# Pacing of the layer-1 neighbour-row gathers on the GPSIMD queue

A Trainium2 kernel in raw Bass, reviewed for correctness before it was run.

## The reference

~~~python
import numpy as np
import jax
import jax.numpy as jnp
def _softmax(x, axis=-1):
    return jax.nn.softmax(x, axis=axis)
def _gelu(x):
    return jax.nn.gelu(x, approximate=True)
def _silu(x):
    return jax.nn.silu(x)
def _sigmoid(x):
    return jax.nn.sigmoid(x)
def _layernorm(x, axis=-1, eps=1e-05):
    m = jnp.mean(x, axis=axis, keepdims=True)
    v = jnp.var(x, axis=axis, keepdims=True)
    return (x - m) / jnp.sqrt(v + eps)
def _scatter_add(tgt, idx, src, axis=0):
    return tgt.at[idx].add(src)
def _segment_sum(src, seg, n):
    return jax.ops.segment_sum(src, seg, n)
kernel_name = 'mk_gnn_resnorm_d2_gnn_r8_81a827'
def setup_inputs(seed: int=0):
    np.random.seed(seed)
    _w = jnp.asarray
    def _rec_inputs():
        import jax
        import jax.numpy as jnp
        _gk = jax.random.key(seed)
        x = -0.000202 + 1 * jax.random.normal(jax.random.fold_in(_gk, 1), (6250, 128), jnp.float32)
        src = jax.random.randint(jax.random.fold_in(_gk, 2), (100000,), 0, 6250, jnp.int32)
        dst = jax.random.randint(jax.random.fold_in(_gk, 3), (100000,), 0, 6250, jnp.int32)
        _o = jnp.argsort(dst, stable=True)
        src = src[_o]
        dst = dst[_o]
        edge_attr_128 = -8.62073e-06 + 0.999901 * jax.random.normal(jax.random.fold_in(_gk, 12), (100000, 128), jnp.float32)
        edge_type_100 = jax.random.randint(jax.random.fold_in(_gk, 14), (100000,), 0, 100, jnp.int32)
        return (x, src, dst, edge_attr_128, edge_type_100)
    x, src, dst, edge_attr_128, edge_type_100 = _rec_inputs()
    def _L0_gnn_setup():
        import jax, jax.numpy as jnp
        import numpy as np
        N_NODES, N_EDGES = (6250, 31250)
        IN_FEAT, OUT_FEAT, NUM_RELS, NUM_HEADS = (128, 128, 100, 4)
        key = jax.random.key(seed)
        ks = jax.random.split(key, 7)
        h = jax.random.normal(ks[0], (N_NODES, OUT_FEAT), dtype=jnp.float32)
        e = jax.random.normal(ks[1], (N_EDGES, IN_FEAT), dtype=jnp.float32)
        fc_w = jax.random.normal(ks[2], (NUM_HEADS * OUT_FEAT, IN_FEAT), dtype=jnp.float32) * 0.05
        attn = jax.random.normal(ks[3], (NUM_RELS, NUM_HEADS, OUT_FEAT), dtype=jnp.float32) * 0.05
        rel = jax.random.randint(ks[4], (N_EDGES,), 0, NUM_RELS, dtype=jnp.int64)
        src = jax.random.randint(ks[5], (N_EDGES,), 0, N_NODES, dtype=jnp.int64)
        dst = jax.random.randint(ks[6], (N_EDGES,), 0, N_NODES, dtype=jnp.int64)
        return {'h': h, 'e': e, 'fc_w': fc_w, 'attn': attn, 'rel': rel, 'src': src, 'dst': dst}
    _L0_gnn_all = _L0_gnn_setup()
    _L0_gnn_in = {k: v for k, v in _L0_gnn_all.items() if k in ('fc_w', 'attn')}
    del _L0_gnn_all
    def _L1_gnn_setup():
        import jax, jax.numpy as jnp
        import numpy as np
        N_NODES = 6250
        N_EDGES = 200000
        D = 128
        NEG_SLOPE = 0.01
        key = jax.random.key(seed)
        ks = jax.random.split(key, 8)
        features = jax.random.normal(ks[0], (N_NODES, D), dtype=jnp.float32)
        edge_index = jax.random.randint(ks[1], (2, N_EDGES), 0, N_NODES, dtype=jnp.int64)
        W = jax.random.normal(ks[2], (D, D), dtype=jnp.float32) * (1.0 / np.sqrt(D))
        b = jax.random.normal(ks[3], (D,), dtype=jnp.float32) * 0.01
        a1_w = jax.random.normal(ks[4], (D,), dtype=jnp.float32) * (1.0 / np.sqrt(D))
        a1_b = jax.random.normal(ks[5], (1,), dtype=jnp.float32) * 0.01
        a2_w = jax.random.normal(ks[6], (D,), dtype=jnp.float32) * (1.0 / np.sqrt(D))
        a2_b = jax.random.normal(ks[7], (1,), dtype=jnp.float32) * 0.01
        return {'features': features, 'edge_index': edge_index, 'W': W, 'b': b, 'a1_w': a1_w, 'a1_b': a1_b, 'a2_w': a2_w, 'a2_b': a2_b}
    _L1_gnn_all = _L1_gnn_setup()
    _L1_gnn_in = {k: v for k, v in _L1_gnn_all.items() if k in ('W', 'b', 'a1_w', 'a1_b', 'a2_w', 'a2_b')}
    del _L1_gnn_all
    return {'x': x, 'src': src, 'dst': dst, 'edge_attr_128': edge_attr_128, 'edge_type_100': edge_type_100, 'L0_gnn_fc_w': _L0_gnn_in['fc_w'], 'L0_gnn_attn': _L0_gnn_in['attn'], 'L1_gnn_W': _L1_gnn_in['W'], 'L1_gnn_b': _L1_gnn_in['b'], 'L1_gnn_a1_w': _L1_gnn_in['a1_w'], 'L1_gnn_a1_b': _L1_gnn_in['a1_b'], 'L1_gnn_a2_w': _L1_gnn_in['a2_w'], 'L1_gnn_a2_b': _L1_gnn_in['a2_b']}
def reference(x, src, dst, edge_attr_128, edge_type_100, L0_gnn_fc_w, L0_gnn_attn, L1_gnn_W, L1_gnn_b, L1_gnn_a1_w, L1_gnn_a1_b, L1_gnn_a2_w, L1_gnn_a2_b):
    import jax
    import jax.numpy as jnp
    def _L0_gnn_ref(h, e, fc_w, attn, rel, src, dst):
        import jax, jax.numpy as jnp
        import numpy as np
        N_NODES, N_EDGES = (6250, 31250)
        IN_FEAT, OUT_FEAT, NUM_RELS, NUM_HEADS = (128, 128, 100, 4)
        num_heads, out_feat = (attn.shape[1], attn.shape[2])
        f = (e @ fc_w.T).reshape(-1, num_heads, out_feat)
        w = attn[rel]
        feat = jnp.sum(jax.nn.leaky_relu(w * f, negative_slope=0.2), axis=1)
        msg = h[src] + feat
        return jax.ops.segment_sum(msg, dst, num_segments=h.shape[0])
    def _L1_gnn_ref(features, edge_index, W, b, a1_w, a1_b, a2_w, a2_b):
        import jax, jax.numpy as jnp
        import numpy as np
        N_NODES = 6250
        N_EDGES = 200000
        D = 128
        NEG_SLOPE = 0.01
        n = features.shape[0]
        h = features @ W.T + b
        s1 = h @ a1_w + a1_b[0]
        s2 = h @ a2_w + a2_b[0]
        src = edge_index[0]
        dst = edge_index[1]
        e = s1[src] + s2[dst]
        e = jnp.where(e >= 0, e, NEG_SLOPE * e)
        m = jax.ops.segment_max(e, src, num_segments=n)
        ex = jnp.exp(e - m[src])
        denom = jax.ops.segment_sum(ex, src, num_segments=n)
        att = ex / denom[src]
        out = jax.ops.segment_sum(att[:, None] * h[dst], src, num_segments=n)
        return out
    edge_index = jnp.stack([src, dst])
    x = _layernorm(x + _L0_gnn_ref(x, edge_attr_128, L0_gnn_fc_w, L0_gnn_attn, edge_type_100, src, dst), axis=-1)
    x = _layernorm(x + _L1_gnn_ref(x, edge_index, L1_gnn_W, L1_gnn_b, L1_gnn_a1_w, L1_gnn_a1_b, L1_gnn_a2_w, L1_gnn_a2_b), axis=-1)
    return x
_drawn_inputs = setup_inputs
def setup_inputs(seed=0):
    import zlib
    import numpy as np
    out = dict(_drawn_inputs(seed))
    spreads = {}
    factors = {'L1_gnn_b': 5.977}
    for name, (base, spread) in spreads.items():
        noise = np.random.default_rng([zlib.crc32(name.encode()), seed]).standard_normal(out[name].shape)
        drawn = base * np.exp(spread * noise) if base else spread * noise
        out[name] = jnp.asarray(drawn.astype(out[name].dtype))
    for name, factor in factors.items():
        out[name] = (out[name] * factor).astype(out[name].dtype)
    return out
~~~

## The kernel before

This version passed the check below.

Parts that the change does not touch are left out, as marked.

~~~python
from contextlib import ExitStack
import concourse.bass as bass
from concourse import mybir
ALU = mybir.AluOpType
ACT = mybir.ActivationFunctionType
AX = mybir.AxisListType
F32 = mybir.dt.float32
BF16 = mybir.dt.bfloat16
I32 = mybir.dt.int32
U16 = mybir.dt.uint16
F16 = mybir.dt.float16
P = 128
N = 6250
E = 100000
NP = P * -(-N // P)
BN = 122
BMUL, BSHIFT = 2149, 18
NS = -(-N // BN)
NX = NS * BN
NLAST = N - (NS - 1) * BN
PMAIN = 112
CHUNKS = [(q, min(q + 8, NS)) for q in range(0, NS, 8)]
HC = 4
HCHUNKS = NS // HC
TG = 4
GE = TG * P
G0 = 4 * -(-E // (4 * GE))
EP = G0 * GE
T0 = G0 * TG
HALF = T0 // 2
# ... lines 31 to 33 left out
W = 64
NREL, NH = 100, 4
D4 = NH * P
SLOTS = 4
S1 = 8
LAG = 5
AHEAD = 5
D1 = 4
HROW = P + 2
HX = P + 3
OROW = P + 1
BIG = 1.0e30
SLOPE0, SLOPE1, EPS = 0.2, 0.01, 1e-5
J = 32
PARTS3 = 3
RSLOTS = 4
RLAG = 3
CH = -(-T1 // P)
TS = CH * P * P
TRASH = 2 * TS
MAX_PASSES = max(-(-NP // W), GE // J)
PASS_IN = 16 * TG * G0 // SLOTS
PASS_SC = 16 * G0 // SLOTS
def build(nc, x, x_t, e, src_pg, dst_pg, dst_g, rel_g, fcT, attn, WT, Wn, b, a1, a1b, a2, a2b, out):
    with ExitStack() as ctx:
        def sb(name, shape, dt=F32):
            return ctx.enter_context(nc.sbuf_tensor(name, shape, dt))
        def sem(name):
            return ctx.enter_context(nc.semaphore(name))
        def sems(name, n):
            return [sem(f"{name}{i}") for i in range(n)]
        base_dram = nc.dram_tensor("base_dram", (2, G0), I32).ap()
        table = nc.dram_tensor("sorted_edges", (TRASH + NS * J, 1), F32).ap()
        h_dram = nc.dram_tensor("h_rows", (NX, HROW), F32).ap()
        loc_dram = nc.dram_tensor("sorted_sources", (TS // GE, GE), BF16).ap()
# ... lines 69 to 198 left out
        s1_parts = msg_flat[:, TG * HROW:TG * HROW + 2 * G1].bitcast(BF16)[:, 0:G1 * PARTS3].rearrange(
            "p (g c) -> p g c", c=PARTS3)
        before = accT[0:NS, 2 * GE:2 * GE + T0]
        before_v = before.rearrange("b (g u) -> b g u", u=TG)
        cum_v = cum.rearrange("b (g u) -> b g u", u=TG)
        bk_b = e_sb[:, 0, :, :].rearrange("p u k -> p (u k)").bitcast(BF16)[:, 0:T0]
        off = e_sb[:, 1, :, :].rearrange("p u k -> p (u k)").bitcast(F16)[:, 0:T0]
        one_row = xg[0:NS, :, :, :].rearrange("p s u k -> p (s u k)")[:, 0:T0]
        FP = [ctx.enter_context(nc.psum_tensor(f"FP{i}", [P, 2, 512], F32)) for i in range(2)]
        WP = [ctx.enter_context(nc.psum_tensor(f"WP{i}", [P, 512], F32)) for i in range(2)]
# ... lines 209 to 213 left out
        EPS_T = ctx.enter_context(nc.psum_tensor("EP", [P, 512], F32))
        AP_ = ctx.enter_context(nc.psum_tensor("AP", [P, 512], F32))
# ... lines 216 to 283 left out
        pass_sems = (*e_in, *rel_in, pk_ready, rel_absd, rel_ready, f_done, w_done,
                     w_copied, z_done, y_done, hs_done, msg_ready, doh_ready, agg_done, acc_done,
                     boh_ready, joh_ready, x_added, r_done, r_copied)
        pass_end = sem("pass_end")
        meet_turn = sem("meet_turn")
        pass_go = sem("pass_go")
        win_step = sem("win_step")
        n_tr = sem("n_tr")
        m_stat = sem("m_stat")
        m_var = sem("m_var")
        m_std = sem("m_std")
        m_inv = sem("m_inv")
        m_rs = sem("m_rs")
        t_cast = sem("t_cast")
        s_ssf = sem("s_ssf")
        pool_step = sem("pool_step")
        n_var = sem("n_var")
        n_std = sem("n_std")
        n_x1 = sem("n_x1")
        n_h = sem("n_h")
        n_hb = sem("n_hb")
        s_srt = sem("s_srt")
        h_out = sem("h_out")
        h_small = sem("h_small")
        out_small = sem("out_small")
        n_s1t = sem("n_s1t")
        n_s1c = sem("n_s1c")
        n_s1g = sem("n_s1g")
        l1_ready = sem("l1_ready")
        old_ready = sem("old_ready")
        raw_ready = sem("raw_ready")
        top_ready = sem("top_ready")
        rest_ready = sem("rest_ready")
        edge_summed = sem("edge_summed")
        edge_sloped = sem("edge_sloped")
        g_in = sems("g_in", S1)
        i1_ready = sem("i1_ready")
        s1_ready = sem("s1_ready")
        s_loc = sem("s_loc")
        loc_out = sem("loc_out")
        loc_in = sems("loc_in", RSLOTS)
        s_dec = sem("s_dec")
        rows_done = sem("rows_done")
        mT_ready = sem("mT_ready")
        pen_ready = sem("pen_ready")
        v_done = sem("v_done")
        m_ready = sem("m_ready")
        decay_ready = sem("decay_ready")
        sm_done = sem("sm_done")
        ed_ready = sem("ed_ready")
        pr_ready = sem("pr_ready")
        sm_read = sem("sm_read")
        spots_ready = sem("spots_ready")
        h_scaled = sem("h_scaled")
        o_done = sem("o_done")
        st_ready = sem("st_ready")
        s_out = sem("s_out")
        NLOADS = 14
        def pass_count(eng):
            eng.wait_ge(s_passes, 1)
            return eng.value_load(passes[0:1, 0:1], min_val=1, max_val=MAX_PASSES)
        def group_count(eng):
            eng.wait_ge(s_count, 1)
            return eng.value_load(more_groups[0:1, 0:1], min_val=0, max_val=G1 - G1_LEAST)
        def meet(eng, p):
            eng.sem_inc(pass_end, 1)
            eng.wait_ge(pass_go, p + 1)
            eng.sem_inc(meet_turn, 1)
        block = ctx.enter_context(nc.Block())
        @block.sync
        def _(sp):
            sp.dma_start(src_i[:, :], src_pg).then_inc(s_load, 16)
            sp.dma_start(dst_win[:, :, :], dst_g.rearrange("(p j k) -> p j k", j=2, k=GE)).then_inc(s_load, 16)
            sp.dma_start(dst_i[:, :], dst_pg).then_inc(s_load, 16)
            sp.dma_start(fc_sb[:, :], fcT).then_inc(s_load, 16)
            sp.dma_start(at_f[:, :], attn).then_inc(s_load, 16)
            sp.dma_start(wt_sb[:, 0:P], WT).then_inc(s_load, 16)
            sp.dma_start(w_out[:, :], Wn).then_inc(s_load, 16)
            for rep, row in ((b_rep[:, 0:P], b), (a_rep[:, 0, :], a2), (a_rep[:, 1, :], a1)):
                sp.dma_start(rep, row.rearrange("(o k) -> o k", o=1).to_broadcast([P, P])).then_inc(s_load, 16)
            for j, (col, bias) in enumerate(((a2, a2b), (a1, a1b))):
                sp.dma_start(a_col[:, j:j + 1], col.rearrange("(k o) -> k o", o=1)).then_inc(s_load, 16)
                sp.dma_start(ab_rep[:, j:j + 1],
                             bias.rearrange("(o k) -> o k", o=1).to_broadcast([P, 1])).then_inc(s_load, 16)
            sp.wait_ge(s_basef, 1)
            sp.dma_start(base_dram.rearrange("c (p j) -> p c j", j=2), bas_f[:, :, :]).then_inc(s_basew, 16)
            sp.wait_ge(s_basew, 16)
            sp.dma_start(win_rep[:, :, :].rearrange("p c g -> p (c g)"),
                         base_dram.rearrange("(o c) g -> o (c g)", o=1).to_broadcast([P, 2 * G0])
                         ).then_inc(s_baser, 16)
            sp.wait_ge(s_fillm, 1)
            sp.dma_start(table[0:TRASH, :].rearrange("(c p r) k -> p c (r k)", p=P, r=D4),
                         zero.rearrange("p (o r) -> p o r", o=1).to_broadcast([P, TRASH // (P * D4), D4])
                         ).then_inc(s_filled, 16)
            sp.wait_ge(acc_free, 1)
            sp.dma_start(accT[:, 0:N], x_t).then_inc(xt_in, 16)
            sp.wait_ge(s_pk, 1)
            def group(g, k, lead):
                if not lead:
                    sp.wait_ge(f_done, 2 * (g - SLOTS + 1))
                sp.dma_start(e_sb[:, k % SLOTS, :, :],
                             e[bass.ds(g * P, P), :].rearrange("p (u k) -> p u k", u=TG)).then_inc(e_in[k % SLOTS], 16)
                if k >= 2 or not lead:
                    sp.wait_ge(rel_absd, g - 1)
                sp.dma_start(rel_sb[:, k % 2, :],
                             rel_g[bass.ds(g, 1), :].to_broadcast([NREL, GE])).then_inc(rel_in[k % 2], 16)
            with sp.Fori(0, pass_count(sp)) as p:
                for k in range(SLOTS):
                    group(k, k, True)
                for g in range(SLOTS, G0):
                    group(g, g % SLOTS, False)
                for k in range(SLOTS):
                    sp.wait_ge(sc_in[k], PASS_SC * (p + 1))
                    sp.sem_inc(sp_turn, 1)
                sp.wait_ge(pass_end, 4)
                for signal in (*pass_sems, pass_end):
                    sp.sem_clear(signal)
                sp.sem_inc(pass_go, 1)
            for side_of in range(2):
                sp.dma_start(tab[:, side_of, :].rearrange("p (c r) -> p c r", r=P),
                             table[side_of * TS:(side_of + 1) * TS, :].rearrange("(c p r) k -> p c (r k)", p=P, r=P)
                             ).then_inc(s_srt, 16)
            def sources(g, k, lead):
                if not lead:
                    sp.wait_ge(mT_ready, g - RSLOTS + 1)
                sp.dma_start(loc_row[:, k % RSLOTS, :],
                             loc_dram[bass.ds(g, 1), :].to_broadcast([P, GE])).then_inc(loc_in[k % RSLOTS], 16)
            for c in range(HCHUNKS):
                sp.wait_ge(n_hb, HC * (c + 1))
                sp.dma_start(h_dram.rearrange("(b p) k -> p b k", p=BN)[0:PMAIN, HC * c:HC * (c + 1), :],
                             h_sb[0:PMAIN, HC * c:HC * (c + 1), 0:HROW]).then_inc(h_out, 16)
                if c == HCHUNKS // 2:
                    sp.wait_ge(s_loc, 1)
                    sp.dma_start(loc_dram.rearrange("g (u r) -> (g u) r", r=P).rearrange("(c p) r -> p c r", p=P),
                                 loc_b.rearrange("p (c r) -> p c r", r=P)).then_inc(loc_out, 16)
            sp.wait_ge(loc_out, 16)
            for k in range(RSLOTS):
                sources(k, k, True)
            more = group_count(sp)
            for g in range(RSLOTS, G1_LEAST - S1):
                sources(g, g % S1, False)
            with sp.Fori(G1_LEAST - S1, sp.snap(more + (G1_LEAST - S1 + 1)), S1) as i:
                for k in range(S1):
                    sources(i + k, k, False)
            sp.wait_ge(h_out, 16 * HCHUNKS)
            sp.wait_ge(h_small, 16 * HCHUNKS)
            for q0, q1 in CHUNKS:
                full = min(q1, NS - 1)
                sp.wait_ge(fin_act, q1 // 2)
                sp.wait_ge(fin_dve, q1 // 2)
                sp.dma_start(out[q0 * BN:full * BN, :].rearrange("(b p) k -> p b k", p=BN)[0:PMAIN, :, :],
                             xn[0:PMAIN, q0:full, :]).then_inc(s_out, 16)
            sp.dma_start(out[(NS - 1) * BN:N, :], xn[0:NLAST, NS - 1, :]).then_inc(s_out, 16)
            sp.wait_ge(s_out, 16 * (len(CHUNKS) + 1))
        @block.gpsimd
        def _(pool):
            pool.iota(iota_i[:, :], pattern=[[1, 2 * P]], base=0, channel_multiplier=0).then_inc(s_iota, 1)
            pool.iota(iota_ci[:, :], pattern=[[0, 1]], base=0, channel_multiplier=1).then_inc(s_iota, 1)
            pool.wait_ge(s_filled, 16)
            def group(g, k, lead):
                pool.wait_ge(pk_ready, g + 1)
                if not lead:
                    pool.wait_ge(x_added, g - SLOTS + 1)
                pool.sem_inc(pool_turn, 1)
                for u in range(TG):
                    pool.indirect_dma_start(xg[:, k, u, 0:P], None, x[:, :], bass.IndirectOffsetOnAxis(
                        ap=pks[:, k, u:u + 1], axis=0)).then_inc(xg_in[k], 16)
            def scatter(g, k, lead):
                pool.wait_ge(r_copied, 2 * g + 2)
                if k:
                    pool.wait_ge(sc_in[k - 1], PASS_SC * p + 16 + (g - k) * 4)
                elif not lead:
                    pool.wait_ge(sc_in[SLOTS - 1], PASS_SC * p + g * 4)
                pool.sem_inc(pool_turn, 1)
                pool.indirect_dma_start(table[:, :], bass.IndirectOffsetOnAxis(ap=ridx[:, k:k + 1], axis=0),
                                        runs[:, k, :], None).then_inc(sc_in[k], 16)
            with pool.Fori(0, pass_count(pool)) as p:
                for k in range(SLOTS):
                    group(k, k, True)
                    if k >= RLAG:
                        scatter(k - RLAG, k - RLAG, True)
                for g in range(SLOTS, G0):
                    group(g, g % SLOTS, False)
                    scatter(g - RLAG, (g - RLAG) % SLOTS, False)
                for j in range(RLAG, 0, -1):
                    scatter(G0 - j, SLOTS - j, False)
                for k in range(SLOTS):
                    pool.wait_ge(xg_in[k], PASS_IN * (p + 1))
                meet(pool, p)
            pool.memset(o_all, 0.0).then_inc(o_zero, 1)
            for c in range(HCHUNKS):
                pool.wait_ge(n_hb, HC * (c + 1))
                pool.dma_start(h_dram.rearrange("(b p) k -> p b k", p=BN)[PMAIN:BN, HC * c:HC * (c + 1), :],
                               h_sb[PMAIN:BN, HC * c:HC * (c + 1), 0:HROW]).then_inc(h_small, 16)
            pool.wait_ge(h_out, 16 * HCHUNKS)
            pool.wait_ge(h_small, 16 * HCHUNKS)
            def group1(g, k, lead):
                pool.wait_ge(i1_ready, g + 1)
                if not lead:
                    pool.wait_ge(o_done, g - S1 + 1)
                pool.sem_inc(pool_turn, 1)
                for u in range(TG):
                    pool.indirect_dma_start(hg[k][:, u, :], None, h_dram[:, :], bass.IndirectOffsetOnAxis(
                        ap=idx1[:, k, u:u + 1], axis=0)).then_inc(g_in[k], 16)
            more = group_count(pool)
            for k in range(S1):
                group1(k, k, True)
            for g in range(S1, G1_LEAST - S1):
                group1(g, g % S1, False)
            with pool.Fori(G1_LEAST - S1, pool.snap(more + (G1_LEAST - S1 + 1)), S1) as i:
                for k in range(S1):
                    group1(i + k, k, False)
            for q0, q1 in CHUNKS:
                full = min(q1, NS - 1)
                pool.wait_ge(fin_act, q1 // 2)
                pool.wait_ge(fin_dve, q1 // 2)
                pool.dma_start(out[q0 * BN:full * BN, :].rearrange("(b p) k -> p b k", p=BN)[PMAIN:BN, :, :],
                               xn[PMAIN:BN, q0:full, :]).then_inc(out_small, 16)
            pool.wait_ge(out_small, 16 * len(CHUNKS))
        @block.scalar
        def _(act):
            act.wait_ge(s_const, 2)
            act.wait_ge(s_pk, 1)
            def numbers(g, k, lead):
                if not lead:
                    act.wait_ge(xg_in[k], PASS_IN * p + 16 * TG + (g - k - SLOTS) * 16)
                nc.scalar.activation(pks[:, k, :], pk[:, bass.ds(g, 1), :].rearrange("p o k -> p (o k)"),
                                     ACT.Copy).then_inc(pk_ready, 1)
            def relation(g, k, lead):
                act.wait_ge(rel_in[k % 2], 16 + (g - k % 2) * 8)
                if not (lead and k == 0):
                    act.wait_ge(rel_ready, g)
                nc.scalar.activation(rel_abs[:, :], rel_sb[:, k % 2, :], ACT.Abs,
                                     bias=neg_col[0:NREL, :]).then_inc(rel_absd, 1)
                act.wait_ge(rel_absd, g + 1)
                if k >= 2 or not lead:
                    act.wait_ge(w_done, TG * (g - 1))
                nc.scalar.activation(rel_oh[:, k % 2, :], rel_abs[:, :], ACT.Relu, bias=1.0,
                                     scale=-1.0).then_inc(rel_ready, 1)
            def copy(g, k, lead, u):
                act.wait_ge(w_done, TG * g + u + 1)
                if u % 2 == 0 and not (lead and 2 * k + u // 2 < 2):
                    act.wait_ge(z_done, 2 * g + u // 2 - 1)
                nc.scalar.activation(w_sb[:, u // 2, u % 2, :], WP[u % 2][:, :], ACT.Copy).then_inc(w_copied, 1)
            def blocks(g, k, lead):
                if k >= 2 or not lead:
                    act.wait_ge(r_done, g - 1)
                for u in range(TG):
                    ins = nc.scalar.activation(boh[:, k % 2, u, :],
                                               onehot[:, :, bass.ds(g * TG + u, 1)].rearrange("p b o -> p (b o)"),
                                               ACT.Identity, bias=0.0, scale=pay[:, bass.ds(g * TG + u, 1)])
                ins.then_inc(boh_ready, 1)
            def compact(g, k, lead):
                act.wait_ge(r_done, g + 1)
                if not lead:
                    act.wait_ge(sc_in[k], PASS_SC * p + 16 + (g - k - SLOTS) * 4)
                nc.scalar.activation(runs[:, k, :], EPS_T[0:NS, 0:J], ACT.Copy).then_inc(r_copied, 1)
                nc.scalar.activation(ridx[:, k:k + 1], spot_i[:, bass.ds(g, 1)], ACT.Copy).then_inc(r_copied, 1)
            def step(g, k, lead, left=SLOTS):
                blocks(g, k, lead)
                copy(g, k, lead, 0)
                copy(g, k, lead, 1)
                if left > 1:
                    relation(g + 1, (k + 1) % SLOTS, lead and k < SLOTS - 1)
                copy(g, k, lead, 2)
                if left > 2:
                    numbers(g + 2, (k + 2) % SLOTS, lead and k < SLOTS - 2)
                copy(g, k, lead, 3)
                compact(g, k, lead)
            with act.Fori(0, pass_count(act)) as p:
                numbers(0, 0, True)
                numbers(1, 1, True)
                relation(0, 0, True)
                for k in range(SLOTS):
                    step(k, k, True)
                for g in range(SLOTS, G0 - SLOTS):
                    step(g, g % SLOTS, False)
                for k in range(SLOTS):
                    step(G0 - SLOTS + k, k, False, SLOTS - k)
                act.wait_ge(pk_ready, G0)
                act.wait_ge(rel_ready, G0)
                act.wait_ge(w_copied, TG * G0)
                act.wait_ge(r_copied, 2 * G0)
                meet(act, p)
            for c in range(HCHUNKS + 1):
                if c:
                    act.wait_ge(m_rs, c)
                    for q in range(HC * (c - 1), HC * c):
                        nc.scalar.activation(xn[:, q, :], turned(q), ACT.Identity, bias=nmr[:, q:q + 1],
                                             scale=rstd[:, q:q + 1]).then_inc(n_x1, 1)
                if c < HCHUNKS:
                    run = slice(HC * c, HC * (c + 1))
                    act.wait_ge(m_var, c + 1)
                    nc.scalar.activation(rstd[:, run], mv[:, run, 1], ACT.Sqrt, bias=eps_col[0:BN, :]).then_inc(m_std, 1)
                if c == HCHUNKS // 2:
                    act.wait_ge(t_turned, 1)
                    nc.scalar.activation(both[:, 0:4 * P], EPS_T[:, :], ACT.Copy)
                    nc.scalar.activation(both[:, 4 * P:CH * P], AP_[:, 0:(CH - 4) * P], ACT.Copy).then_inc(t_cast, 1)
            act.wait_ge(s_dec, 1)
            def idx(g, k, lead):
                if not lead:
                    act.wait_ge(g_in[k], 16 * TG + (g - k - S1) * 8)
                nc.scalar.activation(idx1[:, k, :], sd[:, bass.ds(g * TG, TG)], ACT.Copy).then_inc(i1_ready, 1)
            def block_s1(g, k, lead):
                if not lead:
                    act.wait_ge(sm_done, g - S1 + 1)
                nc.scalar.activation(mparts[:, k, 0, :], s1_parts[:, bass.ds(g, 1), :].rearrange("p o c -> p (o c)"),
                                     ACT.Copy).then_inc(s1_ready, 1)
            def penalty(g, k, lead):
                act.wait_ge(mT_ready, g + 1)
                if k >= SLOTS or not lead:
                    act.wait_ge(v_done, g - 3)
                nc.scalar.activation(pen[:, k % SLOTS, :], mT[:, k % SLOTS, :], ACT.Identity, bias=neg_big[:, :],
                                     scale=BIG).then_inc(pen_ready, 1)
            def decays(g, k, lead):
                act.wait_ge(m_ready, g + 1)
                if k >= SLOTS or not lead:
                    act.wait_ge(st_ready, g - 3)
                nc.scalar.activation(decay[:, k % SLOTS:k % SLOTS + 1], dm[:, k % SLOTS:k % SLOTS + 1], ACT.Exp).then_inc(decay_ready, 1)
            def probs(g, k, lead):
                act.wait_ge(ed_ready, g + 1)
                if k >= 2 or not lead:
                    act.wait_ge(h_scaled, TG * (g - 1))
                nc.scalar.activation(pr[:, k % 2, :], ed[:, k % 2, :], ACT.Exp).then_inc(pr_ready, 1)
            def scale(g, k, lead):
                act.wait_ge(pr_ready, g + 1)
                for u in range(TG):
                    nc.scalar.activation(hg[k][:, u, 0:P + 1], hg[k][:, u, 0:P + 1], ACT.Identity, bias=0.0,
                                         scale=pr[:, k % 2, u:u + 1]).then_inc(h_scaled, 1)
            def step1(g, k, lead, ahead=True):
                if ahead:
                    penalty(g + 2, (k + 2) % S1, lead and k < S1 - 2)
                if not (lead and k < 2):
                    probs(g - 2, (k - 2) % S1, lead)
                    scale(g - 2, (k - 2) % S1, lead)
                if not (lead and k == 0):
                    decays(g - 1, (k - 1) % S1, lead)
            more = group_count(act)
            tail = act.snap(more + (G1_LEAST - S1))
            for k in range(AHEAD):
                idx(k, k, True)
            act.wait_ge(l1_ready, 1)
            for k in range(AHEAD):
                block_s1(k, k, True)
            penalty(0, 0, True)
            penalty(1, 1, True)
            for k in range(S1):
                idx(k + AHEAD, (k + AHEAD) % S1, k < S1 - AHEAD)
                block_s1(k + AHEAD, (k + AHEAD) % S1, k < S1 - AHEAD)
                step1(k, k, True)
            for g in range(S1, G1_LEAST - 2 * S1):
                idx(g + AHEAD, (g + AHEAD) % S1, False)
                block_s1(g + AHEAD, (g + AHEAD) % S1, False)
                step1(g, g % S1, False)
            with act.Fori(G1_LEAST - 2 * S1, act.snap(more + (G1_LEAST - 2 * S1 + 1)), S1) as i:
                for k in range(S1):
                    idx(i + k + AHEAD, (k + AHEAD) % S1, False)
                    block_s1(i + k + AHEAD, (k + AHEAD) % S1, False)
                    step1(i + k, k, False)
            for k in range(S1):
                if k < S1 - AHEAD:
                    idx(tail + (k + AHEAD), k + AHEAD, False)
                    block_s1(tail + (k + AHEAD), k + AHEAD, False)
                step1(tail + k, k, False, k < S1 - 2)
            for k in range(S1 - 2, S1):
                probs(tail + k, k, False)
                scale(tail + k, k, False)
            decays(tail + (S1 - 1), S1 - 1, False)
            for c, (q0, q1) in enumerate(CHUNKS):
                run = slice(q0, q1)
                act.wait_ge(n_var, c + 1)
                nc.scalar.activation(rstd[:, run], mv[:, run, 1], ACT.Sqrt, bias=eps_col[0:BN, :]).then_inc(n_std, 1)
                act.wait_ge(n_rs, c + 1)
                for q in range(q0, q1, 2):
                    nc.scalar.activation(xn[:, q, :], xn[:, q, :], ACT.Identity, bias=nmr[:, q:q + 1],
                                         scale=rstd[:, q:q + 1]).then_inc(fin_act, 1)
        @block.tensor
        def _(pe):
            for q in range(NS):
                pe.wait_ge(s_oh, q + 1)
                for hf in range(2):
                    mm = pe.matmul(WP[hf][0:NS, 0:HALF], sel[:, NS - 1 - q:2 * NS - 1 - q],
                                   onehot[:, q, hf * HALF:(hf + 1) * HALF], start=(q == 0), stop=(q == NS - 1))
            mm.then_inc(s_cnt, 1)
            pe.wait_ge(s_pad, 1)
            pe.matmul(EPS_T[0:NS, 0:1], tri[0:NS, 0:NS], pad_f[:, :], start=True, stop=True).then_inc(s_bb, 1)
            pe.wait_ge(s_long, 1)
            pe.matmul(AP_[:, 0:NS], ones[0:NS, :], long_diag[:, :], start=True, stop=True).then_inc(s_longd, 1)
            pe.wait_ge(s_ge, 1)
            pe.wait_ge(s_passes, 1)
            pe.matmul(AP_[:, 0:G1], ones[0:NS, :], ge[:, :], start=True, stop=True).then_inc(s_bb, 1)
            pe.wait_ge(s_tb, 1)
            for q in range(NS):
                if q >= 2:
                    pe.wait_ge(s_picked, q - 1)
                for hf in range(2):
                    pe.matmul(FP[q % 2][:, hf, 0:HALF], tri_b[:, :], onehot[:, q, hf * HALF:(hf + 1) * HALF],
                              start=True, stop=False)
                    mm = pe.matmul(FP[q % 2][:, hf, 0:HALF], ident_b[:, q:q + 1].to_broadcast([P, P]),
                                   off[:, hf * HALF:(hf + 1) * HALF], start=False, stop=True)
                mm.then_inc(s_rank, 1)
# ... lines 685 to 767 left out
            def rows(g, k, lead):
                pe.wait_ge(g_in[k], 16 * TG + (g - k) * 8)
                if k >= 2 or not lead:
                    pe.wait_ge(v_done, g - 1)
                for u in range(TG):
# ... lines 773 to 775 left out
            def back(g, k, lead):
                pe.wait_ge(m_ready, g + 1)
                pe.wait_ge(s1_ready, g + 1)
                if k >= 2 or not lead:
                    pe.wait_ge(sm_read, g - 1)
                for u in range(TG):
# ... lines 782 to 784 left out
            def attend(g, k, lead):
                pe.wait_ge(spots_ready, g + 1)
                pe.wait_ge(h_scaled, TG * (g + 1))
                if k >= 2 or not lead:
                    pe.wait_ge(st_ready, g - 1)
                for u in range(TG):
# ... lines 791 to 815 left out
        def _(dve):
# ... lines 817 to 879 left out
            v.tensor_copy(pad_f[:, :], tot_i[:, :]).then_inc(s_pad, 1)
            link(v.tensor_tensor(before, cum[:, :], cc[:, :], ALU.subtract))
            v.tensor_tensor(off[0:NS, :].rearrange("b (g u) -> b g u", u=TG), before_v,
                            before_v[:, :, 0:1].to_broadcast([NS, G0, TG]), ALU.subtract).then_inc(s_tb, 1)
# ... lines 884 to 943 left out
            def window(g, k, lead):
                if k >= 2 or not lead:
                    dve.wait_ge(agg_done, g - 1)
                v.tensor_tensor(doh[:, k % 2, :, :],
# ... lines 948 to 1124 left out
            def edge_shift(g, k, lead):
                dve.wait_ge(edge_sloped, g + 1)
                if k >= 2 or not lead:
                    dve.wait_ge(pr_ready, g - 1)
                v.tensor_tensor(ed[:, k % 2, :], el[:, 1, :], sm[:, :, 1], ALU.subtract).then_inc(ed_ready, 1)
# ... lines 1130 to 1135 left out
            def max_old(g, k, lead):
                if k >= 1 or not lead:
                    dve.wait_ge(m_ready, g)
                v.tensor_tensor(top_old[:, :], top[:, :], start_b[:, bass.ds(g, 1)].to_broadcast([P, 2]),
# ... lines 1140 to 1152 left out
            def max_rest(g, k, lead, at):
                dve.wait_ge(top_ready, g + 1)
                if k >= SLOTS or not lead:
                    dve.wait_ge(decay_ready, g - 3)
                v.tensor_tensor(rest[:, :], top[:, 1:2], part(at, 0), ALU.subtract)
# ... lines 1158 to 1238 left out
def kernel(x, src, dst, edge_attr_128, edge_type_100, L0_gnn_fc_w, L0_gnn_attn, L1_gnn_W, L1_gnn_b, L1_gnn_a1_w,
# ... lines 1240 to 1268 left out
    args = [nc.dram_tensor(k, a.shape, mybir.dt.from_np(a.dtype), kind="ExternalInput").ap()
            for k, a in arrays.items()]
    args.append(nc.dram_tensor("out_x2", (N, P), F32, kind="ExternalOutput").ap())
# ... lines 1272 to 1275 left out
~~~

## The change

The layer-1 loop gathers four blocks of `h_dram` rows per group into one of eight `hg` slots. The change holds back a group's gathers until most of the previous group's have come in, using the per-slot `g_in` counts that already exist. At most about one gather of the previous group should then still be in flight when the next four are issued, which bounds the outstanding descriptors while the queue stays fed. The data path and the consumers' waits stay as they were.

~~~diff
--- before.py
+++ after.py
@@ -480,8 +480,11 @@
             def group1(g, k, lead):
                 pool.wait_ge(i1_ready, g + 1)
                 if not lead:
                     pool.wait_ge(o_done, g - S1 + 1)
+                if k or not lead:
+                    before = (k - 1) % S1
+                    pool.wait_ge(g_in[before], 16 * (TG - 1) + (g - 1 - before) * 8)
                 pool.sem_inc(pool_turn, 1)
                 for u in range(TG):
                     pool.indirect_dma_start(hg[k][:, u, :], None, h_dram[:, :], bass.IndirectOffsetOnAxis(
                         ap=idx1[:, k, u:u + 1], axis=0)).then_inc(g_in[k], 16)
~~~

## The check

The check is the build for the chip, then a run in the instruction-level simulator with its race detector on. The run must end, and the outputs must be finite and agree with the reference within bounds. The ways it can end:

A. it passes
B. a data race: two accesses to the same memory (SBUF, PSUM or DRAM) that nothing orders, a PSUM bank conflict among them
C. a semaphore race: a wait that different increments can meet, or an increment or clear that is not ordered with a wait and can change what the wait sees
D. deadlock or hang: instructions wait on each other for ever, whether the build finds the cycle, the simulator stops, or the run times out
E. NaN or inf turns up in an output or on the way
F. wrong values: finite, but they differ from the reference by more than the check allows
G. a read of memory that was never written or still holds another tile's data, or an access out of bounds
H. the build refuses the kernel: no space, an operand or instruction that the hardware rules do not allow, or a check of the builder such as low-precision accumulation
I. the chip stops the program with an error

## The review, before the run

**What the change touches.** Only `group1` in the GPSIMD program changes. It gains one wait on `g_in[before]`, with no new writes and no removed waits. Every data ordering of the passing version therefore still holds.

**Data hazards, safe.**
- `hg[k]` is refilled only after `pool.wait_ge(o_done, g - S1 + 1)`.
- `idx1[:, k, :]` is covered by `i1_ready` on one side and by the ACT wait on `g_in[k]` in `idx` on the other.
- `h_dram` is complete after the full `h_out` and `h_small` waits.
- PE reads `hg[k]` after `16 * TG + (g - k) * 8`, the full count.

**Slot arithmetic, safe.**
- Each use of a slot adds 4 × 16 = 64, and a slot returns every 8 groups. After group g, `g_in[k]` therefore stands at 64 + (g − k)·8.
- For g = 1, `before` = 0 and the threshold is 48.
- For g = 8, k = 0, `before` = 7 and the threshold is 48 on slot 7's first use.
- For g = 9, `before` = 0 and the threshold is 48 + 64 = 112, against a final 128.
- In the `Fori`, k = 0 gives 48 + (i − 8)·8 on slot 7, which is group i − 1. The affine form matches the existing waits.
- Group 0 is skipped by `if k or not lead`.

**Deadlock, safe.** The wait is on DMAs that the same queue has already issued. Those DMAs depend on nothing later, and no consumer must move before they finish. No cycle arises.

**Name reuse, safe.** `before` inside `group1` is a local. The outer `before` view used by the vector program is not rebound.

**The semaphore itself: the least trusted place.** The new line is `pool.wait_ge(g_in[before], 16 * (TG - 1) + (g - 1 - before) * 8)`. The previous group issued four `indirect_dma_start` calls, each with `.then_inc(g_in[k], 16)`, back to back with no wait between them.

On a first use the count goes 0 → 64, and the threshold is 48. Any three of the four gathers can meet it: {0,1,2}, {0,1,3}, {0,2,3} or {1,2,3}. Nothing in the code orders those four completions. The fourth increment is also unordered with the wait, so it may land before or after it.

Issue order on one queue does not repair this. The Trainium skill's page "DMA: Bandwidth & Descriptors" says that DMAs through the same engine or queue are not ordered in their completion. It also says that in-flight DMAs sharing a semaphore make an intermediate value meaningless, because only the full count tells that data has landed.

The rest of the visible kernel avoids this shape:
- Every visible wait on a multi-DMA semaphore asks for the full sum: `16 * TG` for `g_in`, `PASS_IN * (p + 1)` for `xg_in`, and `16 * HCHUNKS` for `h_out`.
- The `scatter` chain waits on a per-slot count that a single DMA raises.
- `fin_act` and `fin_dve` are kept apart, so neither count mixes two engines' increments.

No data relies on the new wait, so the values would be right even if a different gather finished first. A detector that requires a wait to name a definite set of increments would still object, at g = 1 already. With `16 * TG` the wait would name all four.

**The case for passing.** If the detector treats DMAs on the one GPSIMD queue as completing in order, 48 means gathers 0, 1 and 2, and the wait is harmless.

**Numerics and build, safe.** No operand, shape or dtype changes. The wait is built from the same kind of register expression as its neighbours.

Chances: A 25%, B 2%, C 68%, D 3%, E 0%, F 0%, G 0%, H 1%, I 1%.

Forecast: C

## The result

The version failed with a semaphore race.

~~~text
SemaphoreRace: Pool (I-5731) waits for semaphore $204 g_in0 >= 48, which can be met by Pool (I-5719) (incremented it to 16), Pool (I-5722) (incremented it to 32), Pool (I-5725) (incremented it to 48) and also by Pool (I-5722) (incremented it to 32), Pool (I-5725) (incremented it to 48), Pool (I-5728) (incremented it to 64): on hardware the wait may pass after either.
~~~

## The repair

A later version passed the same check. Against the failing version:

~~~diff
--- before.py
+++ after.py
@@ -477,19 +477,19 @@
                                h_sb[PMAIN:BN, HC * c:HC * (c + 1), 0:HROW]).then_inc(h_small, 16)
             pool.wait_ge(h_out, 16 * HCHUNKS)
             pool.wait_ge(h_small, 16 * HCHUNKS)
             def group1(g, k, lead):
                 pool.wait_ge(i1_ready, g + 1)
                 if not lead:
                     pool.wait_ge(o_done, g - S1 + 1)
                 if k or not lead:
                     before = (k - 1) % S1
-                    pool.wait_ge(g_in[before], 16 * (TG - 1) + (g - 1 - before) * 8)
+                    pool.wait_ge(g_in[before], 16 * TG + (g - 1 - before) * 8)
                 pool.sem_inc(pool_turn, 1)
                 for u in range(TG):
                     pool.indirect_dma_start(hg[k][:, u, :], None, h_dram[:, :], bass.IndirectOffsetOnAxis(
                         ap=idx1[:, k, u:u + 1], axis=0)).then_inc(g_in[k], 16)
             more = group_count(pool)
             for k in range(S1):
                 group1(k, k, True)
             for g in range(S1, G1_LEAST - S1):
                 group1(g, g % S1, False)
~~~

## Why

**The fault.** Two lines in `group1` do not fit together:

- `pool.indirect_dma_start(hg[k][:, u, :], ...).then_inc(g_in[k], 16)` runs `TG` = 4 times per group on one semaphore, with no wait between the four.
- `pool.wait_ge(g_in[before], 16 * (TG - 1) + (g - 1 - before) * 8)` waits for three quarters of that group's total.

**The arithmetic.** The message names `g_in0` and the value 48.

- Slot 0 is waited on by this line when g = 1, 9, 17 and so on. The thresholds are 48 + 0, 48 + 64 and 48 + 128.
- Only g = 1, with `before` = 0, gives 48, so I-5731 is the new wait of group 1.
- The four increments to 16, 32, 48 and 64 (I-5719, I-5722, I-5725, I-5728) are the four gathers of group 0. Group 0 is the only earlier user of slot 0.

Any three of those four reach 48. The tool names two such triples: gathers 0, 1, 2 and gathers 1, 2, 3. All four were issued before the wait, and nothing orders their completions. The wait therefore does not say which gathers have landed. The values 16, 32, 48 and 64 match issue order and are not a promise about completion order.

The same form recurs at every later group: at g = 2 on slot 1, and at g = 9 with 112 out of 128. The tool reports one instance. That the others would also be reported is expected from the same arithmetic but was not run.

**The repair.** The only changed line replaces `16 * (TG - 1)` with `16 * TG`.

- At g = 1 the threshold becomes 64, which only all four increments together can reach. At g = 9 it is 128, the full count after two uses.
- Slot `before` is not refilled until seven groups after the waiting one, by the same queue and after this wait. No later increment can stand in for a missing one.
- Nothing waits for ever. The four gathers are already issued and need nothing that comes after the wait.

This is a cure and not a silencing. The wait now has one meaning: the previous group has landed. The version with it passed the same check.

The price is that two groups' gathers no longer overlap on this queue. The first form was meant to let about one gather remain in flight. No timing is shown, so the cost is unknown.

The `i1_ready` wait, the `o_done` wait, `pool.sem_inc(pool_turn, 1)` and the local name `before` have no part in the fault, and all stay unchanged. Dropping the new wait also avoids the race, because the version before the change passed without it.

**Not settled.** The check passes without the pacing; the evidence does not show whether a chip needs it. It also does not show why the tool lists two of the four possible triples.

## On a chip

No wrong data would be expected on a chip from this fault: the early wait guards no data, since the PE reads `hg[k]` only after `16 * TG + (g - k) * 8`, and `o_done` guards the refill. What fails is the promised bound on gathers in flight, because the Trainium skill's page "DMA: Bandwidth & Descriptors" has each of the 16 engines post its own +1, so 48 can come from parts of all four gathers. This rests on the code and that page; no chip run is shown, and whether the looser bound would hurt is not shown.

## The review in hindsight

The review was right, and the deciding step was to set the threshold against the number of increments issued without a wait: "On a first use the count goes 0 → 64, and the threshold is 48." It then refused to read issue order as completion order, and expected the objection "at g = 1 already", which is the wait the tool named. Comparing the new wait with the other visible DMA waits, which ask for a full sum or for a count raised by one DMA at a time, supported this.

One small omission: "Any three of the four gathers can meet it" is true, and the message names two such triples, but the sentence counts whole gathers. By the DMA page it cites, each gather raises the semaphore in steps of one, so on a chip 12 from each of the four also makes 48 with none of them complete. The review's later remark, that an intermediate value is meaningless, covers this in general without working it out. The forecast does not depend on it.

## What to carry to other kernels

When several DMAs raise one semaphore with no wait between them, wait only for their full sum; a smaller threshold can be met by different subsets, and here the race detector rejected one although no data depended on the wait. Check also that no later increment can stand in for a missing one. In a change that adds a pacing or throttling wait, write down the increments outstanding at that point and check that exactly one set of them reaches the threshold. If a finer step is really wanted, the DMA page's rule is one semaphore per in-flight slot, which here would mean a separate one for each of the four gathers.
